# A change to a kernel

A Trainium2 kernel in Tile for eight cores. Each change is traced through the code before it is run; then its result is given, and at the end why.

## The inputs

From the reference program:

~~~python
kernel_name = 'mk_adj_resnorm_d2_adj_r2_12ec9a'
~~~

The reference program's inputs, by name, type and shape, before any split over the cores:

~~~text
x: bfloat16 [4096, 128]
adj: bfloat16 [4096, 4096]
L0_gnn_gcn_w: bfloat16 [128, 128]
L0_gnn_gcn_b: bfloat16 [128]
L0_gnn_ln_g: bfloat16 [128]
L0_gnn_ln_b: bfloat16 [128]
L0_gnn_w_in: bfloat16 [128, 512]
L0_gnn_conv_w: bfloat16 [256, 4]
L0_gnn_conv_b: bfloat16 [256]
L0_gnn_w_xp: bfloat16 [256, 40]
L0_gnn_w_dt: bfloat16 [8, 256]
L0_gnn_b_dt: bfloat16 [256]
L0_gnn_A_log: bfloat16 [256, 16]
L0_gnn_D_skip: bfloat16 [256]
L0_gnn_w_out: bfloat16 [256, 128]
L1_gnn_x2: bfloat16 [4096, 128]
L1_gnn_eps1: bfloat16 [1]
L1_gnn_eps2: bfloat16 [1]
L1_gnn_W1: bfloat16 [3, 128, 128]
L1_gnn_b1: bfloat16 [3, 128]
L1_gnn_W2: bfloat16 [3, 128, 128]
L1_gnn_b2: bfloat16 [3, 128]
L1_gnn_Wm: bfloat16 [128, 256]
L1_gnn_bm: bfloat16 [128]
~~~

## The kernel

This version passes the check below. Parts that the changes do not touch are left out, as marked.

~~~python
import numpy as np
from concourse import bass, mybir
dt = mybir.dt
BF, F32 = dt.bfloat16, dt.float32
ACT = mybir.ActivationFunctionType
OP = mybir.AluOpType
G = [list(range(8))]
NCH = 4
def input_shard_spec():
    return {}
class Plan:
    def __init__(self, res, lat=0.17):
        self.free = {"PE": 0.0, "ACT": 0.0, "DVE": 0.0, "POOL": 0.0}
        self.tok = {}
        self.res = {n: [0.0] * c for n, c in res.items()}
        self.lat = lat
        self.streams = []
        self.win = {}
    def add(self, prio, gen, start=0.0):
        st = {"p": prio, "g": gen, "t": start, "e": None}
        st["n"] = next(gen, None)
        if st["n"] is not None:
            self.streams.append(st)
    def est(self, st):
        o = st["n"]
        t = 0.0
        for d in o.get("deps", ()):
            if d not in self.tok:
                return None
            a, e = self.tok[d]
            t = max(t, a, )
        best = None
        for r in o.get("acq", ()):
            if not self.res[r]:
                return None
            t = max(t, self.res[r][0])
        for i, (e, c) in enumerate(o["eng"]):
            s = t
            if o.get("chain", True):
                s = max(s, st["t"] + (self.lat if st["e"] not in (None, e) else 0.0))
            s = max(s, self.free[e])
            if isinstance(c, tuple):
                w = int(s // 3.4133)
                c = max(c[0] * (0.00053 if self.win.get(w - 1, 0) >= 3072 else 0.00084), 0.027 * c[1])
            p = o.get("pen", (0,) * 4)[i]
            f = s + c + (p(s) if callable(p) else p)
            if best is None or f < best[0]:
                best = (f, s, e, c)
        return best
    def run(self):
        while self.streams:
            cand = []
            for st in self.streams:
                b = self.est(st)
                if b is not None:
                    cand.append((b, st))
            assert cand, [(st["n"], st["p"]) for st in self.streams]
            s0 = min(b[1] for b, _ in cand)
            e0 = next(b[2] for b, _ in cand if b[1] == s0)
            b, st = min(((b, st) for b, st in cand if b[2] == e0 and b[1] <= s0 + 0.15),
                        key=lambda x: (x[1]["p"], x[0][1]))
            _, s, e, c = b
            o = st["n"]
            f = s + c
            self.free[e] = f
            st["t"], st["e"] = f, e
            if e == "PE":
                w = int(s // 3.4133)
                self.win[w] = self.win.get(w, 0) + o["eng"][0][1][0]
            for r in o.get("acq", ()):
                self.res[r].pop(0)
            for r in o.get("rel", ()):
                self.res[r].append(f + self.lat)
                self.res[r].sort()
            for t, extra in o.get("out", ()):
                self.tok[t] = (f + self.lat + extra, e)
            try:
                st["n"] = st["g"].send(e)
            except StopIteration:
                self.streams.remove(st)
def op(eng, cost=None, deps=(), out=(), acq=(), rel=(), chain=True, pen=None):
    if isinstance(eng, str):
        eng = [(eng, cost)]
    if isinstance(out, str):
        out = [(out, 0.0)]
    one = lambda v: (v,) if isinstance(v, str) else tuple(v)
    d = {"eng": eng, "deps": one(deps), "out": [(o, 0.0) if isinstance(o, str) else o for o in out],
         "acq": one(acq), "rel": one(rel), "chain": chain}
    if pen:
        d["pen"] = pen
    return d
def mm(cols, count=1):
    return (cols, count)
def ac(n, ptr=0, sb=0):
    return 0.051 + n / 1200 + 0.042 * sb + 0.093 * ptr
def dv(n, rate=1, ptr=0):
    return (62 + n / rate) / 960 + 0.06 * ptr
def kernel(tc, ins, outs):
    nc = tc.nc
    out = outs[0][:, :]
    ins = {n: t[tuple(slice(None) for _ in t.shape)] for n, t in ins.items()}
    V, S, P, T, Y = nc.vector, nc.scalar, nc.gpsimd, nc.tensor, nc.sync
# ... lines 103 to 105 left out
    with (
        tc.sbuf_pool(name="cst", bufs=1) as cst,
        tc.sbuf_pool(name="big", bufs=1) as big,
        tc.sbuf_pool(name="rot", bufs=2) as rot,
        tc.psum_pool(name="pw", bufs=3) as pw,
        tc.psum_pool(name="pe", bufs=2) as pe,
        tc.psum_pool(name="pb", bufs=2) as pb_,
        tc.psum_pool(name="py", bufs=1) as py_,
    ):
        def psw(shape=(128, 512), dtype=F32):
            return pw.tile(list(shape), dtype, tag="w", name="w")
        def rt_(shape, dtype, tag, bufs=2):
            return rot.tile(list(shape), dtype, tag=tag, name=tag, bufs=bufs)
        rcv = [big.tile([128, 8, 96], BF, name=f"rcv{k}") for k in range(NCH)]
        yr = [big.tile([128, 8, 32], BF, name=f"yr{k}") for k in range(NCH)]
        x1all = [big.tile([128, 8, 128], BF, name=f"x1all{k}") for k in range(NCH)]
        fin = [big.tile([128, 8, 256], BF, name=f"fin{i}") for i in range(2)]
        shared = [t[:] for t in rcv + yr + x1all + fin]
        with tc.collective(replica_groups=G, shared_outs=shared, sems=14) as cc:
            sem = list(cc.sems)
            def send(o, i, rearrange=None, repeat=None):
                s = sem.pop()
                inc = cc.remote_dma_broadcast_einops(o, i, remote_sem=s, rearrange=rearrange, repeat=repeat)
                cc.wait_inc(s, inc, acquire=[o])
            S.preload_act_table_set("natural_log_exp_and_others")
            ones = cst.tile([128, 128], BF, name="ones")
            V.memset(ones[:], 1.0)
            ident = cst.tile([128, 128], BF, name="ident")
            P.affine_select(out=ident[:], in_=ones[:], pattern=[[1, 128]], compare_op=OP.is_equal,
                            fill=0.0, base=0, channel_multiplier=-1)
            pid = Y.partition_id()
            pidg = P.partition_id()
            adjv = ins["adj"].rearrange("(k r) j -> k r j", k=NCH)
            adjr = [big.tile([128, 4096], BF, name=f"adjr{k}") for k in range(NCH)]
            adjh = big.tile([12, 4096], BF, name="adjh")
            x_sb = big.tile([128, 32, 128], BF, name="x_sb")
            x2_sb = big.tile([128, 32, 128], BF, name="x2_sb")
            Y.dma_start(out=adjr[0][:], in_=ins["adj"][bass.ds(pid * 128, 128), :])
            for k in range(NCH):
                Y.dma_start(out=adjh[3 * k:3 * k + 3, :], in_=ins["adj"][bass.ds((pid * 128 + (1024 * k + 4093) % 4096) % 4096, 3), :])
            xv = ins["x"].rearrange("(b p) d -> p b d", p=128)
            for i in range(2):
                Y.dma_start(out=x_sb[:, 16 * i:16 * i + 16, :], in_=xv[:, 16 * i:16 * i + 16, :])
            def ld(name, shape, src, eng, dtype=BF, **kw):
                t = cst.tile(list(shape), dtype, name=name)
                eng.dma_start(out=t[:], in_=src, **kw)
                return t
            row = lambda n: ins[n].rearrange("(o k) -> o k", o=1)
            col = lambda n: ins[n].rearrange("(p o) -> p o", o=1)
            pv = cst.tile([128, 16], BF, name="pv")
# ... lines 156 to 165 left out
            brow = cst.tile([1, 288], BF, name="brow")
# ... lines 167 to 178 left out
            pv2 = cst.tile([128, 8], BF, name="pv2")
# ... lines 180 to 184 left out
            cen = cst.tile([128, 128], BF, name="cen")
            V.tensor_scalar(out=cen[:], in0=ident[:], scalar1=-1.0 / 128, scalar2=None, op0=OP.add)
            onesm = cst.tile([128, 128], BF, name="onesm")
            V.memset(onesm[:], 1.0 / 128)
            onef = cst.tile([128, 1], F32, name="onef")
            V.memset(onef[:], 1.0)
            c40 = cst.tile([128, 1], F32, name="c40")
            V.memset(c40[:], 40.0)
            epsb = cst.tile([128, 1], F32, name="epsb")
            V.memset(epsb[:], 1e-5)
            sel0 = cst.tile([128, 8], BF, name="sel0")
            sel = cst.tile([128, 8], BF, name="sel")
# ... lines 197 to 200 left out
            pvf = cst.tile([128, 3], F32, name="pvf")
            V.tensor_copy(out=pvf[:], in_=pv[:, 0:3])
            wc = cst.tile([128, 4, 256], BF, name="wc")
            negA = cst.tile([32, 16], F32, name="negA")
            S.activation(out=negA[:], in_=alog[:], func=ACT.Exp)
            V.tensor_scalar(out=negA[:], in0=negA[:], scalar1=-1.0, scalar2=None, op0=OP.mult)
            selA = cst.tile([96, 4, 8, 16], BF, name="selA")
# ... lines 208 to 210 left out
            selC = cst.tile([96, 8, 16], BF, name="selC")
            P.affine_select(out=selC[:], in_=ones[0:96, :].rearrange("p (c n) -> p c n", c=8), pattern=[[0, 8], [-1, 16]],
                            compare_op=OP.is_equal, fill=0.0, base=-80, channel_multiplier=1)
            W288 = cst.tile([128, 2, 288], BF, name="W288")
            adjT = big.tile([128, 32, NCH, 132], BF, name="adjT")
            uT = [big.tile([128, 256], BF, name=f"uT{k}") for k in range(NCH)]
            duT = [big.tile([128, 256], BF, name=f"duT{k}") for k in range(NCH)]
            szT = [big.tile([128, 256], BF, name=f"szT{k}") for k in range(NCH)]
            res = [big.tile([128, 128], F32, name=f"res{k}") for k in range(NCH)]
            resP = [big.tile([128, 2, 128], F32, name=f"resP{q}") for q in range(2)]
            hTs = [big.tile([128, 131], BF, name=f"hT{k}") for k in range(NCH)]
            def both(o, i, e):
                if e == "DVE":
                    V.tensor_copy(out=o, in_=i)
                else:
                    S.activation(out=o, in_=i, func=ACT.Copy)
            busy = lambda p: (lambda t: 0.0 if t < T0 else p)
            T0 = 36.0
            EV = lambda n: [("ACT", ac(n)), ("DVE", dv(n))]
            def transposes(k):
                ps = {}
                def tp():
                    for g in range(4):
                        yield op("PE", mm(1024), deps=f"adj{k}", acq="w", out=f"tp{k}{g}", chain=False)
                        ps[g] = psw([128, 8, 128], BF)
                        for j in range(8):
                            b = g * 8 + j
                            T.transpose(ps[g][:, j, :], adjr[k][:, b * 128:(b + 1) * 128], ident[:])
                def ev():
                    for g in range(4):
                        e = yield op(EV(1024), deps=f"tp{k}{g}", rel="w", out=f"adjT{k}{g}", chain=False, pen=(0, busy(0.8)))
                        both(adjT[:, g * 8:(g + 1) * 8, k, 4:132], ps[g][:], e)
                return tp(), ev()
            def setup():
                for k in range(4):
                    yield op("DVE", 0.34, deps="convw", out=f"wc{k}")
                    V.tensor_tensor(out=wc[:, k, :], in0=w_in[:, 0:256], in1=convwb[:, :, k], op=OP.mult)
            def setup2():
                wxT = cst.tile([8, 2, 128], BF, name="wxT")
                yield op("PE", mm(256), deps="wxp", acq="w")
                ps = psw([8, 2, 128], BF)
                for h in range(2):
                    T.transpose(ps[:, h, :], w_xp[:, h, 0:8], ident[:])
                e = yield op(EV(256), rel="w")
                both(wxT[:], ps[:], e)
                yield op("PE", mm(512), acq="w")
                ps = psw([128, 2, 256])
                for h in range(2):
                    T.matmul(ps[:, h, :], lhsT=wxT[:, h, :], rhs=w_dt[:], start=True, stop=True)
                e = yield op(EV(512), rel="w")
                both(W288[:, :, 0:256], ps[:], e)
                yield op("DVE", 0.1, out="W288")
                V.tensor_copy(out=W288[:, :, 256:288], in_=w_xp[:, :, 8:40])
            def halos():
                yield op("PE", mm(384, 32), deps="halo", acq="w")
                ps = psw([128, 32, 12], BF)
                for b in range(32):
                    T.transpose(ps[:, b, :], adjh[:, b * 128:(b + 1) * 128], ident[0:12, 0:12])
                yield op("DVE", dv(384), rel="w", out="halos")
                V.tensor_copy(out=adjT[:, :, :, 1:4], in_=ps[:].rearrange("p b (k r) -> p b k r", k=NCH))
            def silu(ps, o, deps=(), rel=(), out=()):
                e_ = yield op([("ACT", ac(256)), ("DVE", dv(256))], deps=deps, pen=(0, busy(0.3)))
                e = rt_([128, 256], F32, "ve")
                if e_ == "ACT":
                    S.activation(out=e[:], in_=ps, func=ACT.Relu, bias=c40[:])
                else:
                    V.tensor_scalar(out=e[:], in0=ps, scalar1=40.0, scalar2=0.0, op0=OP.add, op1=OP.max)
                yield op("ACT", ac(256, sb=1))
                S.activation(out=e[:], in_=e[:], func=ACT.Exp, scale=-1.0, bias=c40[:])
                yield op("ACT", ac(256, sb=1) + 0.1)
                S.activation(out=e[:], in_=e[:], func=ACT.Ln, bias=onef[:])
                yield op("ACT", ac(256, sb=1))
                S.activation(out=e[:], in_=e[:], func=ACT.Exp, scale=-1.0)
                yield op("DVE", dv(256), rel=rel, out=out)
                V.tensor_tensor(out=o, in0=ps, in1=e[:], op=OP.mult)
            def front(k):
                n = 131
                yield op("PE", mm(16 * n), deps=["xa", f"adjT{k}0", f"adjT{k}1", "halos"], acq="w")
                pa = psw()
                for b in range(16):
# ... lines 291 to 307 left out
                p3 = psw()
                T.matmul(p3[:, 0:n], lhsT=cen[:], rhs=hr[:], start=True, stop=True)
                yield op("ACT", ac(n))
                sq = rt_([128, 131], BF, "sq")
                S.activation(out=sq[:], in_=p3[:, 0:n], func=ACT.Square)
                yield op("PE", mm(n), acq="w")
                p4 = psw()
                T.matmul(p4[:, 0:n], lhsT=onesm[:], rhs=sq[:], start=True, stop=True)
                yield op("ACT", ac(n) + 0.1, rel="w")
                rs = rt_([128, 131], F32, "rs")
                S.activation(out=rs[:], in_=p4[:, 0:n], func=ACT.Ln, bias=epsb[:])
                yield op("ACT", ac(n, sb=1))
                S.activation(out=rs[:], in_=rs[:], func=ACT.Exp, scale=-0.5)
                yield op("DVE", dv(n, 1, 1) + dv(n, 4, 1) + (0.13 if k == 0 else 0), rel="w", out=f"hT{k}")
                hn = rt_([128, 131], BF, "hn")
                V.scalar_tensor_tensor(out=hn[:], in0=p3[:, 0:n], scalar=pvf[:, 1:2], in1=rs[:], op0=OP.mult, op1=OP.mult)
                hT = hTs[k]
                V.tensor_scalar(out=hT[:], in0=hn[:], scalar1=pvf[:, 2:3], scalar2=None, op0=OP.add)
# ... lines 326 to 337 left out
                yield from silu(px[:].rearrange("p h t -> p (h t)"), u[:].rearrange("p h t -> p (h t)"), rel="w")
                yield op("PE", mm(864), deps="W288", acq="w")
                pt = psw()
                T.matmul(pt[:, 0:288], lhsT=ones[0:1, :], rhs=brow[:], start=True, stop=False)
                for h in range(2):
                    T.matmul(pt[:, 0:288], lhsT=u[:, h, :], rhs=W288[:, h, :], start=False, stop=(h == 1))
                snd = rt_([128, 8, 96], BF, "snd")
                e = rt_([128, 256], F32, "se")
                e_ = yield op([("ACT", ac(256)), ("DVE", dv(256))], pen=(0, busy(0.3)))
                if e_ == "ACT":
                    S.activation(out=e[:], in_=pt[:, 0:256], func=ACT.Relu, scale=-1.0, bias=c40[:])
                else:
                    V.tensor_scalar(out=e[:], in0=pt[:, 0:256], scalar1=40.0, scalar2=None, op0=OP.min)
                yield op("ACT", ac(256, sb=1))
                if e_ == "ACT":
                    S.activation(out=e[:], in_=e[:], func=ACT.Exp, scale=-1.0, bias=c40[:])
                else:
                    S.activation(out=e[:], in_=e[:], func=ACT.Exp)
                yield op("ACT", ac(256, sb=1) + 0.1, out=f"sp{k}")
                S.activation(out=e[:], in_=e[:], func=ACT.Ln, bias=onef[:])
                yield op("DVE", dv(256), chain=False)
                V.tensor_copy(out=snd[:, :, 64:96], in_=pt[:, 256:288].unsqueeze(1).to_broadcast([128, 8, 32]))
                yield op("PE", mm(256), acq="w")
                pu = psw([128, 2, 128], BF)
                for h in range(2):
                    T.transpose(pu[:, h, :], u[:, h, :], ident[:])
                yield op("ACT", ac(256), rel="w", out=f"uT{k}")
                S.activation(out=uT[k][:], in_=pu[:].rearrange("p h t -> p (h t)"), func=ACT.Copy)
                r8 = lambda ap: ap.rearrange("p (s c) -> p s c", s=8)
                yield op("DVE", dv(256) + dv(256, 2), deps=[f"uT{k}", f"sp{k}"], rel="w")
                V.tensor_tensor(out=snd[:, :, 0:32], in0=r8(pt[:, 0:256]), in1=r8(e[:]), op=OP.max)
                V.tensor_tensor(out=snd[:, :, 32:64], in0=snd[:, :, 0:32], in1=r8(uT[k][:]), op=OP.mult)
                yield op("POOL", 0.06, out=[(f"rcv{k}", 1.25)])
                send(rcv[k][:], snd[:], rearrange="R p S f -> S p R f")
            def zbranch(k):
                yield op("PE", mm(256), deps=f"hT{k}", acq="w")
                pz = psw()
                T.matmul(pz[:, 0:256], lhsT=hTs[k][:, 3:131], rhs=w_in[:, 256:512], start=True, stop=True)
                yield from silu(pz[:, 0:256], szT[k][:], rel="w")
                yield op([("DVE", dv(256, 2)), ("POOL", 0.55)], deps=f"uT{k}", out=f"z{k}", pen=(0.5, 0))
                V.tensor_tensor(out=duT[k][:], in0=uT[k][:], in1=Dbc[:], op=OP.mult)
            hl = [None] * 4
            pyt = py_.tile([128, 2, 8, 32], F32, name="pyt")
            NU = 8
            def scan(k):
                rT, Cr, dA, pbt, hst, hct = {}, {}, {}, {}, {}, {}
                ys = rt_([128, 8, 32], BF, "ys")
                py = pyt[:, k % 2, :, :]
                def prep():
                    for q in range(2):
                        yield op("PE", mm(512), deps=f"rcv{k}", acq=["e", "rT"])
                        pr = pe.tile([96, 4, 128], BF, tag="e", name="e")
                        for r in range(4):
                            T.transpose(pr[:, r, :], rcv[k][:, 4 * q + r, :], ident[:])
                        e = yield op(EV(512), rel="e", pen=(0, 0.4))
                        rT[q] = rt_([96, 512], BF, "rT")
                        both(rT[q][:], pr[:].rearrange("p r t -> p (r t)"), e)
                        for g in range(4):
                            if g == 1:
                                yield op("PE", mm(512), acq="e")
                                pC = pe.tile([128, 512], F32, tag="e", name="e")
                                T.matmul(pC[:], lhsT=selC[:].rearrange("p c n -> p (c n)"), rhs=rT[q][:], start=True, stop=True)
                                e = yield op(EV(512), acq="Cr", rel="e", out=f"Cr{k}{q}", pen=(0, 0.4))
                                Cr[q] = rt_([128, 4, 128], BF, "Cr")
                                both(Cr[q][:].rearrange("p r t -> p (r t)"), pC[:], e)
                            yield op("PE", mm(512), acq="e", rel=("rT" if g == 3 else ()))
                            pd = pe.tile([128, 512], F32, tag="e", name="e")
                            T.matmul(pd[:], lhsT=selA[:, g, :, :].rearrange("p c n -> p (c n)"), rhs=rT[q][:], start=True, stop=True)
                            yield op("ACT", ac(512), acq="dA", rel="e", out=f"dA{k}{q}{g}")
                            dA[q, g] = rt_([128, 512], F32, "dA", 5)
                            S.activation(out=dA[q, g][:], in_=pd[:], func=ACT.Exp)
                def bprod():
                    for q in range(2):
                        rs = slice(4 * q, 4 * q + 4)
                        for g in range(4):
                            e = yield op([("POOL", 1.0), ("DVE", 0.6)], deps=f"rcv{k}", acq="bT", out=f"bT{k}{q}{g}", chain=False, pen=(0, 1.0))
                            bT = rt_([128, 4, 8, 16], BF, "bT", 5)
                            (P if e == "POOL" else V).tensor_tensor(
                                out=bT[:], in0=rcv[k][:, rs, 32 + 8 * g:40 + 8 * g].unsqueeze(3).to_broadcast([128, 4, 8, 16]),
                                in1=rcv[k][:, rs, 64:80].unsqueeze(2).to_broadcast([128, 4, 8, 16]), op=OP.mult)
                            pbt[q, g, 0] = bT
                def bmm():
                    for q in range(2):
                        for g in range(4):
                            yield op("PE", mm(512), deps=f"bT{k}{q}{g}", acq="b", rel="bT", out=f"pb{k}{q}{g}", chain=False)
                            pb = pb_.tile([128, 4, 128], F32, tag="b", name="b")
                            for r in range(4):
                                T.matmul(pb[:, r, :], lhsT=pbt[q, g, 0][:, r, :, :].rearrange("p c n -> p (c n)"), rhs=ident[:],
                                         start=True, stop=True)
                            pbt[q, g] = pb
                def scans():
                    for q in range(2):
                        for g in range(4):
                            yield op("DVE", 1.15, deps=[f"dA{k}{q}{g}", f"pb{k}{q}{g}"] + ([f"hl{g}{2 * k + q - 1}"] if 2 * k + q else []),
                                     acq="hs", rel=["b", "dA"], out=f"hs{k}{q}{g}", chain=False)
                            hs = rt_([128, 4, 128], BF, "hs", 5)
                            hst[q, g] = hs
                            V.tensor_tensor_scan(out=hs[:].rearrange("p r t -> p (r t)"), data0=dA[q, g][:],
                                                 data1=pbt[q, g][:].rearrange("p r t -> p (r t)"),
                                                 initial=(0.0 if hl[g] is None else hl[g][:]), op0=OP.mult, op1=OP.add)
                def hls():
                    for q in range(2):
                        for g in range(4):
                            if not (k == NCH - 1 and q == 1):
                                yield op("ACT", 0.1, deps=f"hs{k}{q}{g}", out=f"hl{g}{2 * k + q}", chain=False)
                                hl[g] = rt_([128, 1], F32, f"hl{g}")
                                S.activation(out=hl[g][:], in_=hst[q, g][:, 3, 127:128], func=ACT.Copy)
                def outs_():
                    for q in range(2):
                        rs = slice(4 * q, 4 * q + 4)
                        for g in range(4):
                            last = k == NCH - 1 and q == 1
                            e = yield op([("POOL", 1.11), ("DVE", 0.335)], deps=[f"hs{k}{q}{g}", f"Cr{k}{q}"], acq="hc",
                                         rel=["hs"] + (["Cr"] if g == 3 else []), pen=(0, 0.0 if last else 1.5), chain=False)
                            hc = rt_([128, 4, 128], BF, "hc", 5)
                            (P if e == "POOL" else V).tensor_tensor(out=hc[:], in0=hst[q, g][:], in1=Cr[q][:], op=OP.mult)
                            yield op("PE", mm(32, 6), rel="hc")
                            for r in range(4):
                                T.matmul(py[:, 4 * q + r, 8 * g:8 * g + 8], lhsT=hc[:, r, :], rhs=sel[:], start=True, stop=True)
                        e = yield op(EV(128))
                        both(ys[:, rs, :], py[:, rs, :], e)
                    yield op("POOL", 0.06, out=[(f"yr{k}", 0.95)])
                    send(yr[k][:], ys[:], rearrange="R p S f -> S p R f")
                return prep(), bprod(), bmm(), scans(), hls(), outs_()
            def lnorm(s, o):
# ... lines 463 to 473 left out
                return mv, rt
            def gate(k):
                yield op("DVE", 2 * dv(256, 2), deps=[f"yr{k}", f"z{k}"])
                yg = rt_([128, 256], BF, "yg")
                V.tensor_tensor(out=yg[:], in0=yr[k][:].rearrange("p s c -> p (s c)"), in1=duT[k][:], op=OP.add)
                V.tensor_tensor(out=yg[:], in0=yg[:], in1=szT[k][:], op=OP.mult)
                yield op("PE", mm(256), acq="w")
                pg = psw([128, 2, 128], BF)
                for h in range(2):
                    T.transpose(pg[:, h, :], yg[:, h * 128:(h + 1) * 128], ident[:])
                e = yield op(EV(256), rel="w")
                ygd = rt_([128, 2, 128], BF, "ygd")
                both(ygd[:], pg[:], e)
                yield op("PE", mm(256), acq="w")
                po = psw()
                for h in range(2):
                    T.matmul(po[:, 0:128], lhsT=ygd[:, h, :], rhs=w_out[:, h, :], start=(h == 0), stop=(h == 1))
                yield op("DVE", dv(128), rel="w")
                s1 = rt_([128, 128], F32, "s1")
                V.tensor_tensor(out=s1[:], in0=po[:, 0:128], in1=xown[:, k, :], op=OP.add)
                x1 = rt_([128, 128], BF, "x1")
                mv, rt = yield from lnorm(s1[:], x1[:])
                yield op("POOL", 0.06, out=[(f"x1{k}", 1.5)])
                send(x1all[k][:], x1[:], repeat="R p f -> S p R f")
                yield op("POOL", 0.7, out=[(f"res{k}", 3.0)])
                P.tensor_scalar(out=res[k][:], in0=s1[:], scalar1=mv[:, 0:1], scalar2=rt[:], op0=OP.subtract, op1=OP.mult)
                P.tensor_tensor(out=res[k][:], in0=res[k][:], in1=bmb[:], op=OP.add)
                for a in range(2):
                    Y.dma_start(out=resP[k // 2][64 * (k % 2):64 * (k % 2) + 64, a, :], in_=res[k][a:128:2, :])
            WT = cst.tile([128, 8, 128], BF, name="WT")
            pvf2 = cst.tile([128, 8], F32, name="pvf2")
            def weights():
                yield op("DVE", 0.3)
                V.tensor_copy(out=pvf2[:], in_=pv2[:])
                e2 = cst.tile([128, 2], F32, name="e2")
                V.tensor_scalar(out=e2[:], in0=pvf2[:, 0:2], scalar1=2.0, scalar2=None, op0=OP.add)
                for m, W in enumerate((W1, W2)):
                    yield op("PE", mm(384), acq="w")
                    ps = psw([128, 3, 128], BF)
                    for l in range(3):
                        T.transpose(ps[:, l, :], W[:, l, :], ident[:])
                    yield op("ACT", ac(384) + 0.2, rel="w")
                    S.activation(out=WT[:, m * 3, :], in_=ps[:, 0, :], func=ACT.Copy, scale=e2[:, m:m + 1])
                    S.activation(out=WT[:, m * 3 + 1:m * 3 + 3, :], in_=ps[:, 1:3, :], func=ACT.Copy)
                yield op("PE", mm(256), acq="w")
                ps = psw([128, 2, 128], BF)
                for m in range(2):
                    T.transpose(ps[:, m, :], Wm[:, m * 128:(m + 1) * 128], ident[:])
                yield op("ACT", ac(256), rel="w", out="WT")
                S.activation(out=WT[:, 6:8, :], in_=ps[:], func=ACT.Copy)
            def axmm(pa, xs, j0, j1, b0):
                for b in range(j0, j1):
                    T.matmul(pa[:].rearrange("p (k t) -> p k t", k=NCH), lhsT=xs[:, b - b0, :], rhs=adjT[:, b, :, 4:132],
                             start=(b == 0), stop=(b == 31))
            o = {}
            def mlp(m, pa):
                def half(q):
                    eng = ("DVE", "ACT")[q]
                    sl = slice(256 * q, 256 * q + 256)
                    c = (dv(256, 1, 1), ac(256, 1))[q]
                    yield op(eng, c, deps=f"ax{m}", rel="w" if q else ())
                    cur = rt_([128, 256], BF, f"ml{q}")
                    both(cur[:], pa[0][:, sl], eng)
                    for l in range(3):
                        yield op("PE", mm(256), deps="WT", acq="w")
                        nxt = rt_([128, 256], BF, f"ml{q}") if l < 2 else big.tile([128, 256], BF, name=f"o{m}{q}")
                        pm = psw()
                        T.matmul(pm[:, 0:256], lhsT=WT[:, m * 3 + l, :], rhs=cur[:], start=True, stop=True)
                        yield op(eng, c, rel="w", out=f"o{m}{q}{l}")
                        b = pvf2[:, 2 + 3 * m + l:3 + 3 * m + l]
                        if q == 0:
                            V.tensor_scalar(out=nxt[:], in0=pm[:, 0:256], scalar1=b, scalar2=0.0, op0=OP.add, op1=OP.max)
                        else:
                            S.activation(out=nxt[:], in_=pm[:, 0:256], func=ACT.Relu, bias=b)
                        cur = nxt
                    o[m, q] = cur
                return half(0), half(1)
            pax = {0: [None], 1: [None]}
            def ax2():
                for i in range(16):
                    yield op("PE", mm(1024), deps=["x2"] + [f"adjT{k}{g}" for k in range(NCH) for g in range(4)],
                             acq="w" if i == 0 else (), out="ax1" if i == 15 else ())
                    if i == 0:
                        pax[1][0] = psw()
                    axmm(pax[1][0], x2_sb, 2 * i, 2 * i + 2, 0)
            def ax1():
                for k in range(NCH):
                    for i in range(4):
                        yield op("PE", mm(1024), deps=[f"x1{k}", "o102", "o112", "hs310"], acq="w" if k == 0 and i == 0 else (),
                                 out="ax0" if k == NCH - 1 and i == 3 else ())
                        if k == 0 and i == 0:
                            pax[0][0] = psw()
                        axmm(pax[0][0], x1all[k], 8 * k + 2 * i, 8 * k + 2 * i + 2, 8 * k)
            outv = out.rearrange("(q kk r t a) d -> q kk t r (a d)", q=2, kk=2, r=8, t=64, a=2)
            def fina(q):
                yield op("PE", mm(256), deps=[f"o1{q}2", f"o0{q}2"], acq="w")
                pm = psw([128, 2, 128])
                for a in range(2):
                    T.matmul(pm[:, a, :], lhsT=o[1, q][:, a:256:2], rhs=WT[:, 7, :], start=(a == 0), stop=False,
                             skip_group_check=True)
                yield op("PE", mm(256), deps=[f"o0{q}2"])
                for a in range(2):
                    T.matmul(pm[:, a, :], lhsT=o[0, q][:, a:256:2], rhs=WT[:, 6, :], start=False, stop=True,
                             skip_group_check=True)
                xo = rt_([128, 2, 128], BF, "xo")
                s2 = rt_([128, 2, 128], F32, "s2")
                st = rt_([128, 2, 6], F32, "st2")
                mv = rt_([128, 2, 2], F32, "mv2")
                rt = rt_([128, 2, 1], F32, "rt2")
                yield op("DVE", 0.9 + 2 * dv(128), deps=[f"res{2 * q}", f"res{2 * q + 1}"], rel="w")
                V.tensor_tensor(out=s2[:], in0=pm[:], in1=resP[q][:], op=OP.add)
                for a in range(2):
                    V.bn_stats(out=st[:, a, :], in_=s2[:, a, :])
                    V.bn_aggr(out=mv[:, a, :], in_=st[:, a, :])
                yield op("ACT", 0.4)
                S.activation(out=rt[:], in_=mv[:, :, 1:2], func=ACT.Ln, bias=epsb[:])
                S.activation(out=rt[:], in_=rt[:], func=ACT.Exp, scale=-0.5)
                yield op("DVE", 2 * dv(128, 2, 2))
                for a in range(2):
                    V.tensor_scalar(out=xo[:, a, :], in0=s2[:, a, :], scalar1=mv[:, a, 0:1], scalar2=rt[:, a, :],
                                    op0=OP.subtract, op1=OP.mult)
                yield op("POOL", 0.06)
                send(fin[q][:], xo[:].rearrange("p a d -> p (a d)"), repeat="R p f -> S p R f")
                for kk in range(2):
                    Y.dma_start(out=outv[q, kk], in_=fin[q][64 * kk:64 * kk + 64, :, :])
            def x2load():
                yield op("DVE", 0.05, deps="rcv0", out=[("x2", 9.0)])
                V.memset(x2_sb[:, 0, 0:2], 0.0)
                Y.dma_start(out=x2_sb[:], in_=ins["L1_gnn_x2"].rearrange("(b p) d -> p b d", p=128))
            plan = Plan({"w": 3, "e": 2, "b": 2, "dA": 5, "bT": 5, "hs": 5, "hc": 5, "rT": 2, "Cr": 2})
            for e in plan.free:
                plan.free[e] = 16.5
            for n, t in (("adj0", 16.6), ("halo", 16.9), ("xa", 19.8), ("xb", 22.6), ("adj1", 25.8), ("adj2", 29.0), ("adj3", 32.2)):
                plan.tok[n] = (t, "SP")
            def addall(p, gens):
                for g in gens:
                    plan.add(p, g)
            plan.add(-1, halos())
            addall(0, transposes(0))
            plan.add(0.5, setup())
            plan.add(0.6, setup2())
            plan.add(1, front(0))
            plan.tok["convw"] = (23.5, "SP")
            plan.tok["wxp"] = (18.0, "SP")
            plan.add(2, x2load())
            for k in range(1, NCH):
                addall(10 * k - 4, transposes(k))
                plan.add(10 * k - 5, front(k))
            for k in range(NCH):
                for i, g in enumerate(scan(k)):
                    plan.add(10 * k + 7 + 0.1 * (3, 2, 1, 4, 0, 5)[i], g)
                plan.add(10 * k + 9, zbranch(k))
                plan.add(10 * k + 14 if k < 3 else 0, gate(k))
            plan.add(30, weights(), 50.0)
            plan.add(31, ax2(), 50.0)
            addall(32, mlp(1, pax[1]))
            plan.add(40, ax1())
            addall(34, mlp(0, pax[0]))
            for q in range(2):
                plan.add(35 + q, fina(q))
            ET = mybir.EngineType
            with tc.manual_schedule(engines={ET.PE, ET.Activation, ET.DVE, ET.Pool}):
                plan.run()
~~~

## The check

Each version is built for the chip and then run in the instruction-level simulator with its race detector on. The run must end, and the outputs must be finite and agree with the reference within bounds. A version can fail by a data race, a semaphore race, a deadlock, NaN or inf, wrong values, a read of memory that it has not written, or a refusal by the build. The simulator fills memory that was never written with NaN and refuses most reads of bytes that still belong to an earlier tile. Tile gives a tile its slot at its first write; tiles of one tag take their slots in the order in which the code first writes them, while other ready work may be reordered; a deadlock over slots is found when the kernel is built.

## Change 1, to the kernel above

~~~diff
--- before.py
+++ after.py
@@ -8,76 +8,38 @@
 NCH = 4
 def input_shard_spec():
     return {}
-class Plan:
-    def __init__(self, res, lat=0.17):
-        self.free = {"PE": 0.0, "ACT": 0.0, "DVE": 0.0, "POOL": 0.0}
-        self.tok = {}
-        self.res = {n: [0.0] * c for n, c in res.items()}
-        self.lat = lat
-        self.streams = []
-        self.win = {}
-    def add(self, prio, gen, start=0.0):
-        st = {"p": prio, "g": gen, "t": start, "e": None}
-        st["n"] = next(gen, None)
-        if st["n"] is not None:
-            self.streams.append(st)
-    def est(self, st):
-        o = st["n"]
-        t = 0.0
-        for d in o.get("deps", ()):
-            if d not in self.tok:
-                return None
-            a, e = self.tok[d]
-            t = max(t, a, )
-        best = None
-        for r in o.get("acq", ()):
-            if not self.res[r]:
-                return None
-            t = max(t, self.res[r][0])
-        for i, (e, c) in enumerate(o["eng"]):
-            s = t
-            if o.get("chain", True):
-                s = max(s, st["t"] + (self.lat if st["e"] not in (None, e) else 0.0))
-            s = max(s, self.free[e])
-            if isinstance(c, tuple):
-                w = int(s // 3.4133)
-                c = max(c[0] * (0.00053 if self.win.get(w - 1, 0) >= 3072 else 0.00084), 0.027 * c[1])
-            p = o.get("pen", (0,) * 4)[i]
-            f = s + c + (p(s) if callable(p) else p)
-            if best is None or f < best[0]:
-                best = (f, s, e, c)
-        return best
-    def run(self):
-        while self.streams:
-            cand = []
-            for st in self.streams:
-                b = self.est(st)
-                if b is not None:
-                    cand.append((b, st))
-            assert cand, [(st["n"], st["p"]) for st in self.streams]
-            s0 = min(b[1] for b, _ in cand)
-            e0 = next(b[2] for b, _ in cand if b[1] == s0)
-            b, st = min(((b, st) for b, st in cand if b[2] == e0 and b[1] <= s0 + 0.15),
-                        key=lambda x: (x[1]["p"], x[0][1]))
-            _, s, e, c = b
-            o = st["n"]
-            f = s + c
-            self.free[e] = f
-            st["t"], st["e"] = f, e
-            if e == "PE":
-                w = int(s // 3.4133)
-                self.win[w] = self.win.get(w, 0) + o["eng"][0][1][0]
-            for r in o.get("acq", ()):
-                self.res[r].pop(0)
-            for r in o.get("rel", ()):
-                self.res[r].append(f + self.lat)
-                self.res[r].sort()
-            for t, extra in o.get("out", ()):
-                self.tok[t] = (f + self.lat + extra, e)
-            try:
-                st["n"] = st["g"].send(e)
-            except StopIteration:
-                self.streams.remove(st)
+def replay(streams, order):
+    code = {"p": "PE", "a": "ACT", "d": "DVE", "g": "POOL"}
+    for g in streams.values():
+        next(g)
+    for item in order.split():
+        try:
+            streams[item[:-1]].send(code[item[-1]])
+        except StopIteration:
+            pass
+ORDER = """
+wd t0p hp e0a t0p hd t0p e0a t0p e0a f0p e0a up f0p ua up sd f0a wp ua sd f0p f0d wa sd f0p ud f0a sd wp f0p wa
+f0a t1p f0a f0d t1p e1a f0p e1d t1p f0a f0a t1p f0a e1d f0a e1a f0d f1p f0p f1p f0a f0a f0a f0d f0p f1d f0a f1p
+f0d t2p f1a f1p t2p f0g e2a e2a t2p xd B0g B0d P0p e2a t2p P0d B0g M0p e2a B0d P0p M0p f2p B0g B0d f1a P0a S0d
+B0g f1p P0p f1a f2p f1a P0a f1d H0a O0g P0p f2d f1p P0a M0p S0d f1a P0p B0g f2p f1a t3p P0a O0p f2d f1a M0p O0g
+S0d H0a P0p f1a f2p e3a f1d O0p O0g M0p P0a f1p f2a H0a P0p S0d f1a f2p P0a O0p f1a P0p f2a O0g M0p f1a f1d f1p
+P0a f1a S0d P0p f2a t3p H0a P0a O0p e3a P0p f1d M0p f2d t3p f1g P0a O0d O0g H0a f2p S0d e3a P0p B1g P1p f2a f3p
+B1d P0a P1a B1g B1d f2a M0p S0d P1p H0a f2a P0p B1g P1a t3p f2a P1p e3a M1p f2d O0p O0g S1d f2p P1a f3p B1g P0a
+f2a S0d H0a O1g f2a P1p M1p f3a P1a z0p f3p O0p f3d f2a B1g P1p f2d H0a H1a M1p z0a S1d f2p P1a O1p B1g f2a P1p
+z0a f3p f2d P1a M1p O0g S1d f3a wp H1a P1p z0a wa P1a f2g O1g f3p S1d O0p M1p f3a H1a P1p f3a z1p z0a O0g P1a
+O1p f3d P2p H1a z0d M1p z1a P1p S1d P2a B2g f3p P1a P2p z1a P1p B2g B2d f3a M1p P2a O0p z0d z2p P1a O0d B2g P2p
+O1d f3a S1d P1p H1a z1a O1p O1g f3a P1a f3a z2d M1p S1d O0g P1p H1a P2a B2g O1p P1a P2p f3d O1a O1g M2p P2a S1d
+f3p H1a z1a P2p f3a B2g P2a O1p S2d M2p f3a P2p H1a B2g z2a f3a f3d M2p P2a S2d B2g H2a z2a P2p z2a g0d P2a O1g
+M2p z1d H2a z2d P2p z1d f3p g0p P2a O2g z2d O1p S2d f3a P2p g0a yp O1g f3d g0p H2a M2p O2p S2d z3p yp f3g O2g
+z3a O1p z3a yp S2d H2a z3a O1g M2p P3p z3a O2p yp P3a g0d z3d B3g P2a M2p g0d P3p z3d H2a O1p g0a P2p B3g B3d
+yp P3a g0d yp P2a O1d g0g B3g O2d P3p S2d P2p O2p yp P2a O1g O2g yp S2d H2a M2p g0g P2p P3a O2p yp g1d P2a B3g
+O2d P3p H2a S2d M3p P3a g1p O2g yp g1a P3p S3d g1p H2a M3p P3a B3g O2p yp S3d P3p H3a O3g M3p P3a yp g1d P3p
+B3g H3a O2d M3p P3a S3d O3p O2p yp O3g P3p S3d yp P3a M3p O2g H3a P3p O3p S3d M3p H3a yp O3g O2p g1d yp B3g O2d
+M3p g1a m0d O3p O2p P3a g1d m0p O2d O3g m1a m0d P3p m1p P3a m0p m0d O2g m1a g1g P3p g1g S3d O3p m1p P3a m0p m1a
+P3p O3a S3d O3g m1p P3a M3p O3p m1a m0d O3g S3d ap ap g2d O3p O3g ap g2p O3p O3d O3p g2a ap O3a O3g g2p ap g2d
+g2d ap g3d ap g2a g3p g2d ap g3a g2g g2g g3p g3d g3d g3a ap g3d ap g3g g3g ap ap ap ap ap ap n1a n0d n1p n0p
+n1a n0d n1p n0p n1a n0d n1p n0p n1a n0d q1p q1p q0p q0p q1d q0d q1a q1d q0a q1g q0d q0g
+"""
 def op(eng, cost=None, deps=(), out=(), acq=(), rel=(), chain=True, pen=None):
     if isinstance(eng, str):
         eng = [(eng, cost)]
@@ -114,7 +76,7 @@
     ):
         def psw(shape=(128, 512), dtype=F32):
             return pw.tile(list(shape), dtype, tag="w", name="w")
-        def rt_(shape, dtype, tag, bufs=2):
+        def rt_(shape, dtype, tag, bufs=4):
             return rot.tile(list(shape), dtype, tag=tag, name=tag, bufs=bufs)
         rcv = [big.tile([128, 8, 96], BF, name=f"rcv{k}") for k in range(NCH)]
         yr = [big.tile([128, 8, 32], BF, name=f"yr{k}") for k in range(NCH)]
@@ -136,10 +98,9 @@
             pid = Y.partition_id()
             pidg = P.partition_id()
             adjv = ins["adj"].rearrange("(k r) j -> k r j", k=NCH)
-            adjr = [big.tile([128, 4096], BF, name=f"adjr{k}") for k in range(NCH)]
+            adjr = [big.tile([128, 4096], BF, name=f"adjr{k}", tag="A", bufs=4) for k in range(NCH)]
             adjh = big.tile([12, 4096], BF, name="adjh")
             x_sb = big.tile([128, 32, 128], BF, name="x_sb")
-            x2_sb = big.tile([128, 32, 128], BF, name="x2_sb")
             Y.dma_start(out=adjr[0][:], in_=ins["adj"][bass.ds(pid * 128, 128), :])
             for k in range(NCH):
                 Y.dma_start(out=adjh[3 * k:3 * k + 3, :], in_=ins["adj"][bass.ds((pid * 128 + (1024 * k + 4093) % 4096) % 4096, 3), :])
@@ -224,8 +185,6 @@
                     V.tensor_copy(out=o, in_=i)
                 else:
                     S.activation(out=o, in_=i, func=ACT.Copy)
-            busy = lambda p: (lambda t: 0.0 if t < T0 else p)
-            T0 = 36.0
             EV = lambda n: [("ACT", ac(n)), ("DVE", dv(n))]
             def transposes(k):
                 ps = {}
@@ -238,7 +197,7 @@
                             T.transpose(ps[g][:, j, :], adjr[k][:, b * 128:(b + 1) * 128], ident[:])
                 def ev():
                     for g in range(4):
-                        e = yield op(EV(1024), deps=f"tp{k}{g}", rel="w", out=f"adjT{k}{g}", chain=False, pen=(0, busy(0.8)))
+                        e = yield op(EV(1024), deps=f"tp{k}{g}", rel="w", out=f"adjT{k}{g}", chain=False, pen=(0, (0.8)))
                         both(adjT[:, g * 8:(g + 1) * 8, k, 4:132], ps[g][:], e)
                 return tp(), ev()
             def setup():
@@ -269,15 +228,15 @@
                 yield op("DVE", dv(384), rel="w", out="halos")
                 V.tensor_copy(out=adjT[:, :, :, 1:4], in_=ps[:].rearrange("p b (k r) -> p b k r", k=NCH))
             def silu(ps, o, deps=(), rel=(), out=()):
-                e_ = yield op([("ACT", ac(256)), ("DVE", dv(256))], deps=deps, pen=(0, busy(0.3)))
-                e = rt_([128, 256], F32, "ve")
+                e_ = yield op([("ACT", ac(256)), ("DVE", dv(256))], deps=deps, pen=(0, (0.3)))
+                e = rt_([128, 256], F32, "ve", 8)
                 if e_ == "ACT":
                     S.activation(out=e[:], in_=ps, func=ACT.Relu, bias=c40[:])
                 else:
                     V.tensor_scalar(out=e[:], in0=ps, scalar1=40.0, scalar2=0.0, op0=OP.add, op1=OP.max)
                 yield op("ACT", ac(256, sb=1))
                 S.activation(out=e[:], in_=e[:], func=ACT.Exp, scale=-1.0, bias=c40[:])
-                yield op("ACT", ac(256, sb=1) + 0.1)
+                yield op("ACT", ac(256, sb=1))
                 S.activation(out=e[:], in_=e[:], func=ACT.Ln, bias=onef[:])
                 yield op("ACT", ac(256, sb=1))
                 S.activation(out=e[:], in_=e[:], func=ACT.Exp, scale=-1.0)
@@ -313,7 +272,7 @@
                 yield op("PE", mm(n), acq="w")
                 p4 = psw()
                 T.matmul(p4[:, 0:n], lhsT=onesm[:], rhs=sq[:], start=True, stop=True)
-                yield op("ACT", ac(n) + 0.1, rel="w")
+                yield op("ACT", ac(n), rel="w")
                 rs = rt_([128, 131], F32, "rs")
                 S.activation(out=rs[:], in_=p4[:, 0:n], func=ACT.Ln, bias=epsb[:])
                 yield op("ACT", ac(n, sb=1))
@@ -343,7 +302,7 @@
                     T.matmul(pt[:, 0:288], lhsT=u[:, h, :], rhs=W288[:, h, :], start=False, stop=(h == 1))
                 snd = rt_([128, 8, 96], BF, "snd")
                 e = rt_([128, 256], F32, "se")
-                e_ = yield op([("ACT", ac(256)), ("DVE", dv(256))], pen=(0, busy(0.3)))
+                e_ = yield op([("ACT", ac(256)), ("DVE", dv(256))], pen=(0, (0.3)))
                 if e_ == "ACT":
                     S.activation(out=e[:], in_=pt[:, 0:256], func=ACT.Relu, scale=-1.0, bias=c40[:])
                 else:
@@ -353,7 +312,7 @@
                     S.activation(out=e[:], in_=e[:], func=ACT.Exp, scale=-1.0, bias=c40[:])
                 else:
                     S.activation(out=e[:], in_=e[:], func=ACT.Exp)
-                yield op("ACT", ac(256, sb=1) + 0.1, out=f"sp{k}")
+                yield op("ACT", ac(256, sb=1), out=f"sp{k}")
                 S.activation(out=e[:], in_=e[:], func=ACT.Ln, bias=onef[:])
                 yield op("DVE", dv(256), chain=False)
                 V.tensor_copy(out=snd[:, :, 64:96], in_=pt[:, 256:288].unsqueeze(1).to_broadcast([128, 8, 32]))
@@ -374,15 +333,13 @@
                 pz = psw()
                 T.matmul(pz[:, 0:256], lhsT=hTs[k][:, 3:131], rhs=w_in[:, 256:512], start=True, stop=True)
                 yield from silu(pz[:, 0:256], szT[k][:], rel="w")
-                yield op([("DVE", dv(256, 2)), ("POOL", 0.55)], deps=f"uT{k}", out=f"z{k}", pen=(0.5, 0))
-                V.tensor_tensor(out=duT[k][:], in0=uT[k][:], in1=Dbc[:], op=OP.mult)
+                e = yield op([("DVE", dv(256, 2)), ("POOL", 0.55)], deps=f"uT{k}", out=f"z{k}", pen=(0.5, 0))
+                (P if e == "POOL" else V).tensor_tensor(out=duT[k][:], in0=uT[k][:], in1=Dbc[:], op=OP.mult)
             hl = [None] * 4
             pyt = py_.tile([128, 2, 8, 32], F32, name="pyt")
             NU = 8
             def scan(k):
                 rT, Cr, dA, pbt, hst, hct = {}, {}, {}, {}, {}, {}
-                ys = rt_([128, 8, 32], BF, "ys")
-                py = pyt[:, k % 2, :, :]
                 def prep():
                     for q in range(2):
                         yield op("PE", mm(512), deps=f"rcv{k}", acq=["e", "rT"])
@@ -390,7 +347,7 @@
                         for r in range(4):
                             T.transpose(pr[:, r, :], rcv[k][:, 4 * q + r, :], ident[:])
                         e = yield op(EV(512), rel="e", pen=(0, 0.4))
-                        rT[q] = rt_([96, 512], BF, "rT")
+                        rT[q] = rt_([96, 512], BF, "rT", 2)
                         both(rT[q][:], pr[:].rearrange("p r t -> p (r t)"), e)
                         for g in range(4):
                             if g == 1:
@@ -398,7 +355,7 @@
                                 pC = pe.tile([128, 512], F32, tag="e", name="e")
                                 T.matmul(pC[:], lhsT=selC[:].rearrange("p c n -> p (c n)"), rhs=rT[q][:], start=True, stop=True)
                                 e = yield op(EV(512), acq="Cr", rel="e", out=f"Cr{k}{q}", pen=(0, 0.4))
-                                Cr[q] = rt_([128, 4, 128], BF, "Cr")
+                                Cr[q] = rt_([128, 4, 128], BF, "Cr", 2)
                                 both(Cr[q][:].rearrange("p r t -> p (r t)"), pC[:], e)
                             yield op("PE", mm(512), acq="e", rel=("rT" if g == 3 else ()))
                             pd = pe.tile([128, 512], F32, tag="e", name="e")
@@ -443,6 +400,8 @@
                                 hl[g] = rt_([128, 1], F32, f"hl{g}")
                                 S.activation(out=hl[g][:], in_=hst[q, g][:, 3, 127:128], func=ACT.Copy)
                 def outs_():
+                    ys = rt_([128, 8, 32], BF, "ys")
+                    py = pyt[:, k % 2, :, :]
                     for q in range(2):
                         rs = slice(4 * q, 4 * q + 4)
                         for g in range(4):
@@ -532,11 +491,11 @@
                     sl = slice(256 * q, 256 * q + 256)
                     c = (dv(256, 1, 1), ac(256, 1))[q]
                     yield op(eng, c, deps=f"ax{m}", rel="w" if q else ())
-                    cur = rt_([128, 256], BF, f"ml{q}")
+                    cur = rt_([128, 256], BF, f"ml{q}", 3)
                     both(cur[:], pa[0][:, sl], eng)
                     for l in range(3):
                         yield op("PE", mm(256), deps="WT", acq="w")
-                        nxt = rt_([128, 256], BF, f"ml{q}") if l < 2 else big.tile([128, 256], BF, name=f"o{m}{q}")
+                        nxt = rt_([128, 256], BF, f"ml{q}", 3) if l < 2 else big.tile([128, 256], BF, name=f"o{m}{q}")
                         pm = psw()
                         T.matmul(pm[:, 0:256], lhsT=WT[:, m * 3 + l, :], rhs=cur[:], start=True, stop=True)
                         yield op(eng, c, rel="w", out=f"o{m}{q}{l}")
@@ -555,7 +514,7 @@
                              acq="w" if i == 0 else (), out="ax1" if i == 15 else ())
                     if i == 0:
                         pax[1][0] = psw()
-                    axmm(pax[1][0], x2_sb, 2 * i, 2 * i + 2, 0)
+                    axmm(pax[1][0], x2s[0], 2 * i, 2 * i + 2, 0)
             def ax1():
                 for k in range(NCH):
                     for i in range(4):
@@ -575,8 +534,8 @@
                 for a in range(2):
                     T.matmul(pm[:, a, :], lhsT=o[0, q][:, a:256:2], rhs=WT[:, 6, :], start=False, stop=True,
                              skip_group_check=True)
-                xo = rt_([128, 2, 128], BF, "xo")
-                s2 = rt_([128, 2, 128], F32, "s2")
+                xo = rt_([128, 2, 128], BF, "xo", 2)
+                s2 = rt_([128, 2, 128], F32, "s2", 2)
                 st = rt_([128, 2, 6], F32, "st2")
                 mv = rt_([128, 2, 2], F32, "mv2")
                 rt = rt_([128, 2, 1], F32, "rt2")
@@ -596,41 +555,24 @@
                 send(fin[q][:], xo[:].rearrange("p a d -> p (a d)"), repeat="R p f -> S p R f")
                 for kk in range(2):
                     Y.dma_start(out=outv[q, kk], in_=fin[q][64 * kk:64 * kk + 64, :, :])
+            x2s = []
             def x2load():
-                yield op("DVE", 0.05, deps="rcv0", out=[("x2", 9.0)])
+                yield op("DVE", 0.05, deps=["rcv0", "adjT03"], out=[("x2", 9.0)])
+                x2_sb = big.tile([128, 32, 128], BF, name="x2_sb", tag="A", bufs=4)
+                x2s.append(x2_sb)
                 V.memset(x2_sb[:, 0, 0:2], 0.0)
                 Y.dma_start(out=x2_sb[:], in_=ins["L1_gnn_x2"].rearrange("(b p) d -> p b d", p=128))
-            plan = Plan({"w": 3, "e": 2, "b": 2, "dA": 5, "bT": 5, "hs": 5, "hc": 5, "rT": 2, "Cr": 2})
-            for e in plan.free:
-                plan.free[e] = 16.5
-            for n, t in (("adj0", 16.6), ("halo", 16.9), ("xa", 19.8), ("xb", 22.6), ("adj1", 25.8), ("adj2", 29.0), ("adj3", 32.2)):
-                plan.tok[n] = (t, "SP")
-            def addall(p, gens):
-                for g in gens:
-                    plan.add(p, g)
-            plan.add(-1, halos())
-            addall(0, transposes(0))
-            plan.add(0.5, setup())
-            plan.add(0.6, setup2())
-            plan.add(1, front(0))
-            plan.tok["convw"] = (23.5, "SP")
-            plan.tok["wxp"] = (18.0, "SP")
-            plan.add(2, x2load())
-            for k in range(1, NCH):
-                addall(10 * k - 4, transposes(k))
-                plan.add(10 * k - 5, front(k))
+            st = {"h": halos(), "s": setup(), "u": setup2(), "x": x2load(), "w": weights(), "y": ax2(), "a": ax1()}
             for k in range(NCH):
-                for i, g in enumerate(scan(k)):
-                    plan.add(10 * k + 7 + 0.1 * (3, 2, 1, 4, 0, 5)[i], g)
-                plan.add(10 * k + 9, zbranch(k))
-                plan.add(10 * k + 14 if k < 3 else 0, gate(k))
-            plan.add(30, weights(), 50.0)
-            plan.add(31, ax2(), 50.0)
-            addall(32, mlp(1, pax[1]))
-            plan.add(40, ax1())
-            addall(34, mlp(0, pax[0]))
-            for q in range(2):
-                plan.add(35 + q, fina(q))
+                st[f"t{k}"], st[f"e{k}"] = transposes(k)
+                st[f"f{k}"] = front(k)
+                st[f"z{k}"] = zbranch(k)
+                st[f"g{k}"] = gate(k)
+                for n, g in zip("PBMSHO", scan(k)):
+                    st[f"{n}{k}"] = g
+            st["m0"], st["m1"] = mlp(1, pax[1])
+            st["n0"], st["n1"] = mlp(0, pax[0])
+            st["q0"], st["q1"] = fina(0), fina(1)
             ET = mybir.EngineType
             with tc.manual_schedule(engines={ET.PE, ET.Activation, ET.DVE, ET.Pool}):
-                plan.run()
+                replay(st, ORDER)
~~~

### Trace

1. The hunks in order.
 - `Plan` is replaced by `replay(streams, order)` and a fixed `ORDER`.
 - The `rt_` default goes from `bufs=2` to `bufs=4`.
 - The `adjr` tiles take `tag="A", bufs=4`, and the early `x2_sb` is deleted.
 - `busy`/`T0` go, and some costs and penalties change.
 - `ve` gets 8 slots. `rT`, `Cr`, `xo` and `s2` are pinned at 2, and `ml{q}` gets 3.
 - `duT` may now be written by Pool.
 - `ys` and `py` move into `outs_`.
 - `ax2` reads `x2s[0]`, and `x2load` creates `x2_sb` under tag `A`.
 - The stream table `st` replaces the `plan.add` calls.

2. `replay`: `next(g)` runs each generator to its first yield, and each `send` runs the body behind that yield. No engine instruction precedes a first yield. `outs_` calls `rt_` for `ys` there, but a slot is only taken at the first write. A stream is complete only if it has as many items as yields, so the counts decide.

3. Short streams.
 - `t0p` to `t3p` and `e0` to `e3` each appear four times.
 - `up ua up ua ud` is the five of `setup2`. `sd` appears four times.
 - `wd wp wa wp wa wp wa` is the seven of `weights`. `hp hd` and `xd` are complete.
 - `yp` occurs 16 times, all before the first `m0d`.
 - Each half of `n` has 7 items, ending `n1a n0d`. `q0` and `q1` each have p p d a d g, the six of `fina`.
 No work is dropped here.

4. `front` is partly left out. `f0` reads p p a p d p a p a a d p a a a a d p a a a d p a d g. The visible tail agrees: square, `p4`, Ln, Exp, `hT`, the projection, four `silu` steps before the product, `pt`, three activations, a copy, `pu`, `uT`, the products and the send. `f1` has the same pattern with d or a at the evacuations. `lnorm` is also left out; `g0` to `g3` all read d p a p d d a d g g, which agrees with the visible yields around it.

5. Does any item read a Python handle or buffer before its producer in code order?
 - `ap`: ten occur before `g3g g3g` and six after. Chunks 9 and 10 (k = 2) follow `g2g`, and chunks 13 to 16 (k = 3) follow `g3g`.
 - `g3d` follows the last `O3a O3g`, which sends `yr3`.
 - `S2d` first appears after at least five `H1a`, so `hl[0]` is the tile of k=1, q=1.
 - `xd` precedes the first `yp`, so `x2s[0]` exists.
 These close on the order string.

6. PSUM tag `w` has three slots. First trips: `t0p` 1, `hp` 2, `e0a` 1, `t0p` 2, `hd` 1, `t0p` 2, `e0a` 1, `t0p` 2, `e0a` 1, `f0p` 2, `e0a` 1, `up` 2. No write finds all three slots held by a reader placed later. At the end, `ap` holds one slot until `n1a n0d`. The `n1p n0p` pairs then hold two and the following `n1a n0d` free them; `q1p q1p q0p q0p` hold two. In the middle the long-held `pax[1]` leaves two slots, and the interleaving there (for example `f3p` beside `g0p`) always has the evacuation before the next pair. The string has the form of a run of the old planner under its `w: 3` bound. No cycle shows.

7. Does `py` mix chunks? `pyt` is 2·8·32·4 = 2048 bytes, one bank, with halves picked by k % 2. `O2` may write half 0 only after the last `O0d` copy, which is issued before the first `O2p`. `O1d` likewise precedes the first `O3p`. Each matmul has `start=True, stop=True`. The Trainium skill's PSUM page says that `first_mm` clears bits of the bank but not data, so the other half keeps its values; nothing here accumulates. PE against ACT or DVE on that bank is within one tensor, which Tile serializes.

8. Tag `A`: `adjr[0..3]` and `x2_sb` are five tiles for four slots, each 8192 bytes per partition. The first write of the fifth is `V.memset(x2_sb[:, 0, 0:2], 0.0)` at `xd`. The slot of `adjr[0]` frees when the 32 transposes of `t0p` have read it. All four `t0p` precede `xd`, and no PE work before them waits on that memset. So DVE waits for finished work and no cycle arises.
 The large `Y.dma_start` covers bytes that the memset did not touch. Could it meet the transposes? It overlaps the memset, so it waits for it, and the memset waits for the release; `adjr[0]`'s loading DMA was awaited by the transposes. The chain is ordered. The loads of `adjr[1..3]` are in left-out lines ahead of the streams, where the code writes them before `x2_sb`.

9. `duT` on Pool: both inputs are SBUF bf16, as is the output, so it would be legal. In `ORDER` every last `z` item is `d`, so DVE is used anyway. Pool's other work (`hc`, `bT`, `res`) touches SBUF only.

10. Semaphores: `sems=14`; sends are 4 for `rcv`, 4 for `yr`, 4 for `x1all` and 2 for `fin`, which is 14. Each has its own semaphore. `ORDER` is one constant, so all cores pop in the same order.

11. Rotating depth: can more slots break anything? `ve` with 8 and `snd` with 4 only delay reuse. `ml{q}` with 3 has one tile read while the next is written. `xo` with 2 serves q = 0 and 1.

12. Space, bytes per partition.
 - `big`: rcv 6144, yr 2048, x1all 8192, fin 8192, tag A 32768, adjh 8192, x_sb 8192, adjT 33792, uT/duT/szT 6144, res and resP 4096, hTs about 1152, the four `o` tiles 2048: about 120960.
 - `rot`: ve 8192, se 4096, snd 6144, dA 10240, bT/hs/hc 15360, rT and Cr 4096, ys/yg/ygd/s1 8192, ml 3072, xo and s2 3072, x1 1024, rs 2176, sq and hn 2304, plus `hr`, `u` and small ones near 5000: about 73000.
 - `cst`: the visible tiles and the loads implied by use come to about 17600.
 The sum is about 211500 against about 208 KiB. The left-out tiles keep this from being exact. Without sharing tag `A` the 8192 bytes more would not fit; with it the printed part does.

13. Weighing: the streams are complete, consumers follow producers, slot waits point backwards and operands are legal. The riskiest new access is the memset and DMA into `adjr[0]`'s slot; it is closed by `t0p` four times before `xd` and the memset ahead of the DMA. The residual risks are SBUF space in the left-out lines and a slot cycle in the long order. The forecast is a pass.

Verdict before the run: it passes the check (chance of passing: 80 in 100).

### Result

The version passed the check.

## Why change 1 passed

A near version deadlocked:

~~~text
concourse.bass_interp.DeadlockException: Deadlock detected!
Tile ve_1195 (needed by I-1196, InstTensorScalarPtr from kernel.py::237) is waiting for a slot of tag 've' (without tag= or offset=, a tile's tag is its name) of pool 'rot' (bufs=2); all of that tag's slots are held by ve_1119, ve_1152.
Tile b_1226 (needed by I-1227, InstMatmult from kernel.py::383) is waiting for a slot of tag 'b' (without tag= or offset=, a tile's tag is its name) of pool 'pb' (bufs=2); all of that tag's slots are held by b_1154, b_1197.
[cut]
~~~

From that version to this one (the hunks that bear on the fault; 8 others are left out):

~~~diff
--- before.py
+++ after.py
@@ -231,5 +230,5 @@
             def silu(ps, o, deps=(), rel=(), out=()):
                 e_ = yield op([("ACT", ac(256)), ("DVE", dv(256))], deps=deps, pen=(0, (0.3)))
-                e = rt_([128, 256], F32, "ve")
+                e = rt_([128, 256], F32, "ve", 8)
                 if e_ == "ACT":
                     S.activation(out=e[:], in_=ps, func=ACT.Relu, bias=c40[:])
~~~

The first wait that the message names is on tag `ve`, in `silu`. In `ORDER` the DVE item `z2d` is the evacuation of `zbranch(2)`, and it makes the first write of a new `ve`.

Two older `ve` tiles are still live there:
- `zbranch(1)`'s, first written at `z1a` and last read by the first `z1d`.
- `front(3)`'s, first written at its `f3a` after the projection and last read by the next `f3d`.

Both `f3d` and `z1d` come after `z2d` on the same engine, whose order `manual_schedule` fixes. Three tiles are therefore needed at once, and `e = rt_([128, 256], F32, "ve", 8)` provides eight.

The near version had two. Its message fits: `ve_1195`, needed by an `InstTensorScalarPtr` (the DVE branch of `silu`), waits while `ve_1119` and `ve_1152` hold both slots. These are likely the `zbranch(1)` and `front(3)` tiles; the message does not name the streams. The `b_1226` wait follows: the next `S1d`, which would free a `b` slot, stands behind `z2d`.

The deciding rule, from the message and the order: on an engine whose order `manual_schedule` fixes, a tile's first write may not wait for a slot freed only by later work on its own engine. The kernel before the change passed with two `ve` slots under the order that `Plan` chose; `Plan` did not count `ve`, and that order is not printed.

On a chip. No chip run of this version is shown, and a pass in the simulator leaves that open.

The trace in hindsight. The forecast was right, but the deciding slot was never traced. Step 11 treats the deeper tags as harmless, "only delay reuse", and step 13 says slot waits point backwards; neither counts live `ve` tiles at `z2d`, where three meet. Step 6 counted only PSUM tag `w`, and for the middle argued from "the form of a run of the old planner". Step 6's example is misplaced: `f3p g0p` comes before the first `yp`, so `pax[1]` is not yet held there, and `pt`, `pu` and `pg` fill all three `w` slots. No number in the trace proved false. Step 4 rested on the partly left-out `front` and `lnorm`, step 8 on left-out loads, and step 12 on estimates for unseen tiles. The result settles the doubts on SBUF space and on a slot cycle for the build and simulator.

To carry over. When a planner is replaced by a fixed per-engine order, count for each rotating tag how many tiles are live at each first write, especially tags the planner never counted. A slot whose last reader comes later on the engine that makes the first write must not be the one needed.
